# A change to a kernel

A Trainium2 kernel in raw Bass. Each change is traced through the code before it is run; then its result is given, and at the end why.

## The inputs

The reference program's inputs, by name, type and shape:

~~~text
r_items: int32 [2048]
r_users: int32 [2048]
r_history_users: int32 [2048, 100]
L0_rec_item_table: float32 [12500, 128]
L0_rec_user_table: float32 [62500, 128]
L0_rec_W1: float32 [384, 1024]
L0_rec_b1: float32 [1024]
L0_rec_g1: float32 [1024]
L0_rec_be1: float32 [1024]
L0_rec_a1: float32 [1]
L0_rec_W2: float32 [1024, 512]
L0_rec_b2: float32 [512]
L0_rec_g2: float32 [512]
L0_rec_be2: float32 [512]
L0_rec_a2: float32 [1]
L0_rec_W3: float32 [512, 1]
L0_rec_b3: float32 [1]
~~~

## The kernel

This version passes the check below. Parts that the changes do not touch are left out, as marked.

~~~python
import itertools
from contextlib import ExitStack
import concourse.bass as bass
from concourse import mybir
P = 128
F32 = mybir.dt.float32
I32 = mybir.dt.int32
ALU = mybir.AluOpType
ACT = mybir.ActivationFunctionType
AX_X = mybir.AxisListType.X
GROUP = 4
GROUPS = 4
RING = GROUP * GROUPS
MIN_SLOTS = 20
FIRST_SLOTS = RING + 4 * GROUP
TOP = 8
END_PARTS = ((0, 2), (2, 1), (3, 1))
OWN_SLOTS = 5
DICE_EPS = 0.001
BN_EPS = 1e-05
CHUNK = 256
FILLERS = (10, 8)
SIGNED = 6
def recommender_kernel(nc, items, users, history, item_table, user_table, W1, b1, g1, be1, a1,
                       W2, b2, g2, be2, a2, W3, b3, out):
    B, HIST = history.shape
    N_ITEM, D = item_table.shape
    N_USER = user_table.shape[0]
    D_IN, D1 = W1.shape
    D2 = W2.shape[1]
    TILES = B // P
    KX, M1, M2 = D_IN // P, D1 // P, D2 // P
    spans = [(0, P), (P, P)] + [(b, CHUNK) for b in range(CHUNK, B, CHUNK)]
    N_SPANS = len(spans)
    NARROW = 2
    DIRECT = 3
    QUARTER = 4 * P
    Z_DVE = 2
    FIRST = 2 * P
    Z_POOL = 1
    EARLY = 8
    LOW, HIGH = HIST // 2, HIST - MIN_SLOTS
    BINS = HIGH - LOW + 1
    LAST, LAST_ITEM = N_USER - 1, N_ITEM - 1
    SLOTS = TILES * HIST
    COLS = SLOTS + HIST + 2 * RING
    PAIRS = SLOTS // GROUP + TILES + 1
    assert D == P and D_IN == 3 * P and B % CHUNK == 0 and TILES * P == B
    assert CHUNK == 2 * P and N_USER % 2 == 0 and BINS * TILES <= 512 and 2 * TILES * TILES <= 512
    with ExitStack() as ctx:
        def sb(name, shape, dt=F32):
            return ctx.enter_context(nc.sbuf_tensor(name, shape, dt))
        def sem(name):
            return ctx.enter_context(nc.semaphore(name))
        h1 = sb("h1", [P, M1, B])
        w1 = sb("w1", [P, KX, D1])
# ... lines 57 to 59 left out
        WHOSE, OUT = HIST, HIST + 2
        ROW = HIST + 4
# ... lines 62 to 85 left out
        h2 = wide[:, 0:M2 * B].rearrange("p (m b) -> p m b", m=M2)
# ... lines 87 to 126 left out
        tile_slots = sb("tile_slots", [P, TILES], I32)
        ends_f = sb("ends_f", [P, TILES + 1])
        ends = sb("ends", [P, TILES + 1], I32)
        top = sb("top", [P, TOP])
        slot_idx = sb("slot_idx", [P, RING], I32)
        rows = sb("rows", [P, RING, D])
        dev_sq = rows.rearrange("p j d -> p (j d)")
        assert RING * D >= M1 * CHUNK and spans[0][1] + spans[1][1] == CHUNK
        prod = sb("prod", [P, GROUP, D])
        scaled = sb("scaled", [P, GROUP, D])
        ranked = sb("ranked", [P, 2, ROW])
        own = sb("own", [P, 2, D])
        last_row = sb("last_row", [P, D])
        last_item = sb("last_item", [P, D])
        last_prod = sb("last_prod", [P, D])
        last_score = sb("last_score", [P, 1])
        last_weight = sb("last_weight", [P, 1])
        last_scaled = sb("last_scaled", [P, D])
        both_T = sb("both_T", [P, 2 * P])
        pooled_T = sb("pooled_T", [P, P])
        ident = sb("ident", [P, P])
        mean_of1 = sb("mean_of1", [P, P])
        ones = sb("ones", [P, P])
        n_par = 3 * M1 + 4 * M2
        par_rows = sb("par_rows", [n_par, P])
        par = sb("par", [P, n_par])
        alphas = sb("alphas", [P, 2])
        rest = sb("rest", [P, 2])
        over = sb("over", [P, 2])
# ... lines 156 to 166 left out
        scale2 = sb("scale2", [P, M2])
        shift2 = sb("shift2", [P, M2])
# ... lines 169 to 187 left out
        ps = ctx.enter_context(nc.psum_tensor("ps", [P, 8, 512], F32))
# ... lines 189 to 200 left out
        hist_sign = [ps[:, 4 + 2 * i:6 + 2 * i, :].rearrange("p a f -> p (a f)")[:, 0:n_idx // 2] for i in range(2)]
        in_bin = ps[:, 4, 0:BINS * TILES].rearrange("p (c t) -> p c t", t=TILES)
        rows_ps = ps[:, 6, 0:ROW]
        own_ps = ps[:, 7, 0:2 * D]
        filler_ps = ps[:, 7, 3 * P:4 * P]
        par_ps = ps[:, 2, 256:256 + n_par]
        pooled_ps = ps[:, 1, 0:P]
        l1_ps = ps[:, 2:4, :].rearrange("p a (m b) -> p (a m) b", b=P)
        user_now = ps[:, 4, 0:D]
        turn_ps = ps[:, 5, 0:2 * P]
        l2_ps = [ps[:, 2 * i:2 * i + 2, :].rearrange("p a (m b) -> p (a m) b", b=CHUNK) for i in range(2)]
        idle_ps = ps[:, 0, 0:P]
        avg_ps = [ps[:, 4 + 3 * i, 0:CHUNK] for i in range(2)]
        inv_ps = [ps[:, 5, i * CHUNK:(i + 1) * CHUNK] for i in range(2)]
        var_ps = ps[:, 6, 0:CHUNK]
        counted_ps = [ps[:, i, :] for i in range(3)]
        turned_ps = [ps[:, 3 + i, :] for i in range(2)]
        y_ps = ps[:, 0, 0:TILES]
        weighted_ps = [ps[:, i, :] for i in (5, 6, 7, 1, 2)]
        RING_W = 5
# ... lines 221 to 259 left out
        turned = sem("turned")
        both_kept = sem("both_kept")
# ... lines 262 to 274 left out
        multiplied = sem("multiplied")
        dotted = sem("dotted")
        scored = sem("scored")
        slot_scaled = sem("slot_scaled")
        rows_free = sem("rows_free")
        end_scaled = sem("end_scaled")
        end_multiplied = sem("end_multiplied")
        end_dotted = sem("end_dotted")
        end_scored = sem("end_scored")
        slot_summed = sem("slot_summed")
        pooled = sem("pooled")
        pooled_kept = sem("pooled_kept")
        l1_done = sem("l1_done")
        l1_kept = sem("l1_kept")
        stats_done = sem("stats_done")
        passed = sem("passed")
        aggregated = sem("aggregated")
        bn_rooted = [sem(f"bn_rooted{n}") for n in (1, 2)]
        bn_step = [sem(f"bn_step{n}") for n in (1, 2)]
        bn_ready = [sem(f"bn_ready{n}") for n in (1, 2)]
# ... lines 295 to 316 left out
        z_pool = sem("z_pool")
# ... lines 318 to 336 left out
        N_CONSTS = 16
        IDS_FIXED_1, IDS_FIXED_2 = 6, 14
        BINS_READ = 29
        N_FIRST, N_IDENT = 2, 4
        def hold(eng, semaphore, value):
            if not isinstance(value, int):
                eng.wait_ge(semaphore, value)
                eng.sem_inc(passed, 1)
            elif value > 0:
                eng.wait_ge(semaphore, value)
        def end_of(eng, t):
            return eng.value_load(ends[0:1, t + 1:t + 2], min_val=MIN_SLOTS * (t + 1), max_val=HIST * (t + 1))
        def more_of(eng, i):
            return eng.value_load(more[0:1, i:i + 1], min_val=1, max_val=TILES - OWN_SLOTS)
        def chunk(c):
            return slice(spans[c][0], spans[c][0] + spans[c][1])
        def tiles_of(c):
            return range(spans[c][0] // P, (spans[c][0] + spans[c][1]) // P)
        def dev_of(c):
            return dev[c % 3][:, 0:M1 * spans[c][1]]
        def squares_of(c):
            at = M1 * spans[0][1] if c == 1 else 0
            return dev_sq[:, at:at + M1 * spans[c][1]]
        def by_block(flat, m):
            return flat.rearrange("p (m b) -> p m b", m=m)
        def stats_of(c):
            return () if c == 0 else (0, slice(0, CHUNK)) if c == 1 else (c - 1, chunk(c))
        def by_other(c):
            return range(3, M1) if c == 0 else range(0, M1) if c in (2, 4) else range(5, M1) if c == 3 else range(M1 - 2, M1)
        def z_before(q):
            return 0 if q == 0 else 2 * (M2 - Z_DVE) if q == 1 else 2 * (M2 - Z_DVE) + M2 - Z_POOL + (q - 2) * M2
        def others(c):
            return sum(len(by_other(x)) for x in range(1, c + 1))
        block = ctx.enter_context(nc.Block())
        @block.sync
        def _(sp):
# ... lines 373 to 387 left out
            sp.dma_start(bias3[:, :], b3.rearrange("(a b) -> a b", a=1).to_broadcast([P, 1])).then_inc(alphas_loaded, 16)
            sp.dma_start(w1[:, :, :], W1.rearrange("(k p) n -> p k n", p=P)).then_inc(w1_loaded, 16)
            sp.dma_start(w2[:, :, :], W2.rearrange("(k p) n -> p k n", p=P)).then_inc(w2_loaded, 16)
            sp.wait_ge(y_kept, 1)
# ... lines 392 to 394 left out
        def _(pool):
            nc.gpsimd.iota(col_no[:, :], [[1, P]], base=1, channel_multiplier=0,
                           allow_small_or_imprecise_dtypes=True).then_inc(consts_made, 1)
            nc.gpsimd.memset(goes_on[:, :], 1.0).then_inc(consts_made, 1)
            nc.gpsimd.memset(ident[:, :], 0.0).then_inc(consts_made, 1)
            pool.wait_ge(consts_made, N_IDENT - 1)
            nc.gpsimd.affine_select(out=ident[:, :], in_=ident[:, :], compare_op=ALU.not_equal, fill=1.0,
# ... lines 402 to 426 left out
            def set_flags(i):
                pool.wait_ge(prep, (IDS_FIXED_1, IDS_FIXED_2)[i])
                nc.gpsimd.tensor_scalar(people[:, :, OUT + i], ids_fix[:, i * TILES:(i + 1) * TILES], float((LAST, LAST_ITEM)[i]), None,
                                        ALU.is_equal).then_inc(flags_set, 1)
            def gather_own(i, of, idx):
                nc.gpsimd.indirect_dma_start(of, None, (user_table, item_table)[i],
                                             bass.IndirectOffsetOnAxis(idx, 0)).then_inc(own_landed[i], 16)
            for i in range(2):
                pool.wait_ge(own_found, i + 1)
# ... lines 436 to 439 left out
            for i in range(2):
                with pool.Fori(0, more_of(pool, i)) as s:
                    hold(pool, own_moved[i], s + 1)
                    nc.gpsimd.tensor_copy(next_idx[:, i:i + 1], own_idx[:, bass.ds(s + (i * TILES + OWN_SLOTS), 1)]).then_inc(next_found[i], 1)
                    hold(pool, next_found[i], s + 1)
                    gather_own(i, next_row[:, i, :], next_idx[:, i:i + 1])
            def gather(q, j):
                s = q * GROUP + j
                nc.gpsimd.indirect_dma_start(rows[:, s, :], None, user_table,
                                             bass.IndirectOffsetOnAxis(slot_idx[:, s:s + 1], 0)).then_inc(landed[s], 16)
            def relay(q, count):
                for j in range(GROUP):
                    pool.wait_ge(landed[q * GROUP + j], count)
                    pool.sem_inc(arrived, 1)
# ... lines 454 to 474 left out
            pool.sem_inc(stream_over, 1)
            pool.wait_ge(bn_ready[0], 1)
            def normalise(c):
                for k in by_other(c):
                    nc.gpsimd.tensor_scalar(h1[:, k, chunk(c)], h1[:, k, chunk(c)], scale1[:, k:k + 1],
                                            shift1[:, k:k + 1], ALU.mult, ALU.add).then_inc(normed_other, 1)
# ... lines 481 to 494 left out
            for c in range(1, N_SPANS):
                normalise(c)
                if c >= DIRECT:
                    halve_blocks(c)
            pool.wait_ge(whose_kept, TILES)
            for t in range(TILES):
                nc.gpsimd.tensor_scalar(back[:, t, :], col_no[:, :], whose[:, t, 0:1], None, ALU.is_equal).then_inc(backs_made, 1)
                nc.gpsimd.tensor_scalar(at_place[:, t, :], col_no[:, 0:TILES], whose[:, t, 1:2], None,
                                        ALU.is_equal).then_inc(backs_made, 1)
            pool.wait_ge(bn_ready[1], 1)
            k, of = M2 - 1, slice(QUARTER, 2 * QUARTER)
            assert Z_POOL == 1
            nc.gpsimd.tensor_scalar(h2[:, k, of], h2[:, k, of], scale2[:, k:k + 1], shift2[:, k:k + 1],
                                    ALU.mult, ALU.add).then_inc(z_pool, 1)
            for q in range(B // QUARTER - 1):
                for k in range(M2):
                    of = slice(q * QUARTER, (q + 1) * QUARTER)
                    if q == 0 and k < Z_DVE:
                        pool.wait_ge(z_first, Z_DVE + k + 1)
                    elif q == 0:
                        pool.wait_ge(z_normed, M2 - Z_DVE + (k - Z_DVE) + 1)
                    elif q == 1 and k >= M2 - Z_POOL:
                        pool.wait_ge(z_pool, 1)
                    else:
                        pool.wait_ge(z_normed, z_before(q) + k + 1)
                    nc.gpsimd.tensor_scalar(zw[:, k, of], h2[:, k, of], w3c[:, k:k + 1], None, ALU.mult).then_inc(zw_pool, 1)
            pool.wait_ge(backs_made, 2 * TILES)
            for t in range(TILES - 1):
# ... lines 523 to 525 left out
        def _(dve):
# ... lines 527 to 600 left out
            dve.wait_ge(prep, 33)
            def find_places(t, j, of=slice(0, M1)):
                shape = [P, of.stop - of.start, P]
                nc.vector.scalar_tensor_tensor(places[:, of, j, :],
                                               rank.rearrange("p (m j) -> p m j", j=2)[:, of, j].unsqueeze(2).to_broadcast(shape),
                                               -float(t * P), col_no[:, 0:P].unsqueeze(1).to_broadcast(shape),
                                               ALU.add, ALU.is_equal).then_inc(places_found, 1)
            def find_own_places(i, t):
                shape = [P, OWN_SLOTS, P]
                nc.vector.scalar_tensor_tensor(own_places[i], own_rank[:, i, 0:OWN_SLOTS].unsqueeze(2).to_broadcast(shape),
                                               -float(t * P), col_no[:, 0:P].unsqueeze(1).to_broadcast(shape),
                                               ALU.add, ALU.is_equal).then_inc(own_places_found[i], 1)
                with dve.Fori(0, own_more[i]) as s:
                    hold(dve, more_used[i], own_more[i] * t + s + 1)
                    nc.vector.scalar_tensor_tensor(more_places[i][:, :], own_rank[:, i, bass.ds(s + OWN_SLOTS, 1)].to_broadcast([P, P]),
                                                   -float(t * P), col_no[:, 0:P],
                                                   ALU.add, ALU.is_equal).then_inc(more_found[i], 1)
# ... lines 618 to 628 left out
            def find_top(t, before):
                hold(dve, keys_cut, before)
                nc.vector.max(top[:, :], ranked[:, t % 2, 0:HIST]).then_inc(top_found, 1)
            def hand_top(col, before):
                hold(dve, top_found, before + 1)
                nc.vector.tensor_scalar(stream[:, bass.ds(col, TOP)], top[:, :], -1.0, float(LAST), ALU.mult, ALU.add).then_inc(sorted_out, 1)
            def cut_top(t, before):
                hold(dve, sorted_out, before + 1)
                of = ranked[:, t % 2, 0:HIST]
                nc.vector.match_replace(of, top[:, :], of, 0.0).then_inc(keys_cut, 1)
# ... lines 639 to 668 left out
            def slots_of(t):
                return dve.value_load(tile_slots[0:1, t:t + 1], min_val=MIN_SLOTS, max_val=HIST)
            def rounds_of(slots):
                return (slots + (TOP - 1)) >> 3
# ... lines 673 to 693 left out
            def layer1_stats(t):
                dve.wait_ge(l1_kept, M1 * (t + 1))
                for m in range(M1):
                    nc.vector.bn_stats(stats1[:, m, t, :], h1[:, m, t * P:(t + 1) * P]).then_inc(stats_done, 1)
# ... lines 698 to 718 left out
            def weigh_end(g, t, bound):
                for i, (j, n) in enumerate(END_PARTS):
                    hold(dve, arrived, g * GROUP + (j + n))
                    part = bass.ds(g * GROUP + (t * GROUP + j), n)
                    nc.vector.tensor_tensor(prod[:, j:j + n, :], rows[:, bass.ds((g & (GROUPS - 1)) * GROUP + j, n), :],
                                            user_now.unsqueeze(1).to_broadcast([P, n, D]), ALU.mult).then_inc(end_multiplied, 1)
                    dve.wait_ge(end_multiplied, i + 1)
                    nc.vector.tensor_reduce(raw[:, part], prod[:, j:j + n, :], AX_X, ALU.add).then_inc(end_dotted, 1)
                    dve.wait_ge(end_dotted, i + 1)
                    nc.vector.scalar_tensor_tensor(score[:, part], slot_no[:, bass.ds(g * GROUP + j, n)], bound, raw[:, part],
                                                   ALU.is_lt, ALU.mult).then_inc(end_scored, 1)
# ... lines 730 to 764 left out
                def group(r):
                    if isinstance(r, int) and not t:
                        return r
                    return (dve.snap(r + g0) if t else r).with_bounds(max_val=HIST * (t + 1) // GROUP - 1)
# ... lines 769 to 854 left out
            def center(c):
                w = spans[c][1]
                dve.wait_ge(avg_ready, c + 1)
                if c >= 3:
                    dve.wait_ge(dice_done, 2 * (c - 2))
                nc.vector.tensor_tensor(by_block(dev_of(c), M1), h1[:, :, chunk(c)],
                                        avg_ps[c % 2][:, 0:w].unsqueeze(1).to_broadcast([P, M1, w]),
                                        ALU.subtract).then_inc(dev_ready, 1)
            def halve_squares(c, first):
                w = spans[c][1]
                sq = by_block(squares_of(c), M1)
                if first:
                    dve.wait_ge(squared, c)
                    nc.vector.tensor_tensor(sq[:, 0:4, :], sq[:, 0:4, :], sq[:, 4:8, :], ALU.add).then_inc(sq_step, 1)
                else:
                    dve.wait_ge(sq_step, 2 * c - 1)
                    nc.vector.tensor_tensor(sq[:, 0:2, :], sq[:, 0:2, :], sq[:, 2:4, :], ALU.add).then_inc(sq_step, 1)
                    dve.wait_ge(sq_step, 2 * c)
                    dve.wait_ge(var_ready, c)
                    nc.vector.tensor_tensor(sq_sum[:, 0:w], sq[:, 0, :], sq[:, 1, :], ALU.add).then_inc(sq_summed, 1)
            def invert(c):
                w = spans[c][1]
                dve.wait_ge(rooted, c + 1)
                nc.vector.reciprocal(inv_ps[c % 2][:, 0:w], root[c % 2][:, 0:w]).then_inc(inverted, 1)
            def scale(c):
                w = spans[c][1]
                dve.wait_ge(inverted, c + 1)
                m = M1 // 2
                for k in range(0, M1, m):
                    of = by_block(dev_of(c), M1)[:, k:k + m, :]
                    nc.vector.tensor_tensor(of, of, inv_ps[c % 2][:, 0:w].unsqueeze(1).to_broadcast([P, m, w]),
                                            ALU.mult).then_inc(arg_ready, 1)
            def mix(c):
                if c == 0:
                    dve.wait_ge(par_ready, 6)
                for half in (slice(0, 4), slice(4, M1)):
                    dve.wait_ge(gated, 2 * c + half.stop // 4)
                    nc.vector.scalar_tensor_tensor(h1[:, half, chunk(c)], by_block(dev_of(c), M1)[:, half, :], over[:, 0:1],
                                                   h1[:, half, chunk(c)], ALU.add, ALU.mult).then_inc(dice_done, 1)
            def count_chunk(c):
                at, users_at = stats_of(c)
                dve.wait_ge(l2_kept, M2 * (c + 1))
                for k in range(M2):
                    nc.vector.bn_stats(stats2[:, k, at, :], h2[:, k, users_at]).then_inc(l2_stats_done, 1)
# ... lines 899 to 940 left out
            for users_at, k in itertools.product((slice(0, FIRST), slice(FIRST, QUARTER)), range(Z_DVE)):
                of = h2[:, k, users_at]
                nc.vector.tensor_scalar(of, of, scale2[:, k:k + 1], shift2[:, k:k + 1], ALU.mult, ALU.add).then_inc(z_first, 1)
            def count(t):
                dve.wait_ge(z_for_count, t + 1)
                nc.vector.bn_stats(stats3[:, t, :], counted_ps[t % 3]).then_inc(z_counted, 1)
            def aggregate(t):
                dve.wait_ge(z_counted, t + 1)
                nc.vector.bn_aggr(mv3[:, t, :], stats3[:, t, :]).then_inc(bn_step[1], 1)
            def spread(of):
                dve.wait_ge(bn_step[1], M2 + 3 + of.stop)
                nc.vector.tensor_scalar(var2[:, of], mv3[:, of, 1], float(D2), D2 * DICE_EPS,
                                        ALU.mult, ALU.add).then_inc(var2_ready, 1)
            def make_args(of, before):
                dve.wait_ge(inv2_step, before)
                nc.vector.scalar_tensor_tensor(minus_arg[:, of], mv3[:, of, 0], -1.0, inv2[:, of],
                                               ALU.mult, ALU.mult).then_inc(arg2_ready, 1)
            def invert_root(of):
                y, v, x = inv2[:, of], var2[:, of], guess[:, :]
                dve.wait_ge(var2_ready, 2)
                nc.vector.tensor_scalar(y.bitcast(I32), v.bitcast(I32), -0.5, float(0x5f3759df), ALU.mult, ALU.add).then_inc(guessed, 1)
                for i in range(3):
                    dve.wait_ge(guessed, 3 * i + 1)
                    nc.vector.tensor_tensor(x, y, y, ALU.mult).then_inc(guessed, 1)
                    dve.wait_ge(guessed, 3 * i + 2)
                    nc.vector.scalar_tensor_tensor(x, x, -0.5, v, ALU.mult, ALU.mult).then_inc(guessed, 1)
                    dve.wait_ge(guessed, 3 * i + 3)
                    nc.vector.scalar_tensor_tensor(y, x, 1.5, y, ALU.add, ALU.mult).then_inc(guessed if i < 2 else inv2_step, 1)
            def sum_up(t):
                dve.wait_ge(gated2, t + 1)
                dve.wait_ge(z_weighted, t + 1)
                nc.vector.scalar_tensor_tensor(gate[:, t, :], gate[:, t, :], over[:, 1:2], weighted_ps[t % RING_W],
                                               ALU.add, ALU.mult, accum_out=y_sum[:, t:t + 1]).then_inc(y_summed, 1)
# ... lines 974 to 1001 left out
        def _(act):
# ... lines 1003 to 1025 left out
            def keep_rows(t):
                act.wait_ge(rows_placed, t + 1)
                if t >= 2:
                    act.wait_ge(user_kept, t - 1)
                    act.wait_ge(item_set, t - 1)
                nc.scalar.activation(ranked[:, t % 2, :], rows_ps, ACT.Copy).then_inc(tile_kept, 1)
                nc.scalar.activation(whose[:, t, :], rows_ps[:, WHOSE:WHOSE + 2], ACT.Copy).then_inc(whose_kept, 1)
            keep_rows(0)
            act.wait_ge(most_ready, 1)
            for i in range(2):
                with act.Fori(0, more_of(act, i)) as s:
                    hold(act, own_landed[i], s * 16 + (OWN_SLOTS + 1) * 16)
                    nc.scalar.activation(own_rows[i][:, bass.ds(s + OWN_SLOTS, 1), :], next_row[:, i, :], ACT.Copy).then_inc(own_moved[i], 1)
            act.wait_ge(last_loaded, 32)
            act.wait_ge(plan_ready, 1)
            begin = [0]
            def keep_layer1(t, first):
                act.wait_ge(l1_done, 2 * t + first // 4 + 1)
                if t == TILES - 1:
                    act.wait_ge(stats_done, M1 * t + first + 4)
                for m in range(first, first + 4):
                    nc.scalar.activation(h1[:, m, t * P:(t + 1) * P], l1_ps[:, m, :], ACT.Identity,
                                         bias=b1c[:, m:m + 1]).then_inc(l1_kept, 1)
            def scale_rows(g, t, after):
                by_slot = t == TILES - 1 and after is end_scaled
                if not by_slot:
                    hold(act, scored, g + (t + 1))
                for j in range(GROUP):
                    if by_slot:
                        act.wait_ge(end_scored, END_PARTS.index(max(part for part in END_PARTS if part[0] <= j)) + 1)
                    hold(act, slot_summed, g * GROUP + (t * GROUP + j - GROUP + 1 + GROUP))
                    nc.scalar.activation(scaled[:, j, :], rows[:, bass.ds((g & (GROUPS - 1)) * GROUP + j, 1), :], ACT.Copy,
                                         scale=score[:, bass.ds(g * GROUP + (t * GROUP + j), 1)]).then_inc(
                                             slot_scaled if j < GROUP - 1 else after, 1)
            for t in range(TILES):
                begin.append(end_of(act, t))
                g0, g1 = begin[t] >> 2 if t else 0, begin[t + 1] >> 2
                act.wait_ge(last_weighed, t + 1)
                if t:
                    act.wait_ge(pooled, t)
                nc.scalar.activation(last_scaled[:, :], last_row[:, :], ACT.Copy,
                                     scale=last_weight[:, 0:1]).then_inc(last_ready, 1)
                for i in range(3):
                    scale_rows(g0 + i, t, rows_free)
                    if i == 0:
                        act.wait_ge(turned, t + 1)
                        nc.scalar.activation(both_T[:, :], turn_ps, ACT.Copy).then_inc(both_kept, 1)
                    elif t:
                        keep_layer1(t - 1, 4 * i - 4)
                    elif i == 1:
                        keep_rows(1)
                with act.Fori(g0 + 3, g1) as g:
                    scale_rows(g, t, rows_free)
                if t + 2 < TILES:
                    keep_rows(t + 2)
                scale_rows(g1, t, end_scaled)
                if t == 0:
                    act.wait_ge(par_ready, 2)
                act.wait_ge(pooled, t + 1)
                nc.scalar.activation(pooled_T[:, :], pooled_ps, ACT.Copy).then_inc(pooled_kept, 1)
            act.wait_ge(dried, 1)
            nc.scalar.activation(root_dry[:, :], ones[:, 0:1], ACT.Sqrt).then_inc(root_used, 1)
            keep_layer1(TILES - 1, 0)
            keep_layer1(TILES - 1, 4)
            act.wait_ge(aggregated, 1)
            act.wait_ge(slot_no_made, 4)
            nc.scalar.activation(bn_s[:, :], bn_v[:, :], ACT.Sqrt, bias=bn_eps[:, 0:1], scale=2.0 / TILES).then_inc(bn_rooted[0], 1)
            act.wait_ge(bn_ready[0], 1)
            def normalise(c, of=range(M1)):
                for k in of:
                    if k not in by_other(c):
                        nc.scalar.activation(h1[:, k, chunk(c)], h1[:, k, chunk(c)], ACT.Identity,
                                             bias=shift1[:, k:k + 1], scale=scale1[:, k:k + 1]).then_inc(normed_act, 1)
            def take_root(c):
                w = spans[c][1]
                act.wait_ge(var_ready, c + 1)
                if c >= 2:
                    act.wait_ge(inverted, c - 1)
                nc.scalar.activation(root[c % 2][:, 0:w], var_ps[:, 0:w], ACT.Sqrt, bias=var_eps[:, 0:1]).then_inc(rooted, 1)
            def square(c):
                if c > 1:
                    act.wait_ge(sq_summed, c - 1)
                elif c == 0:
                    act.wait_ge(stream_over, 1)
                act.wait_ge(dev_ready, c + 1)
                n = M1 * spans[c][1]
                if c:
                    nc.scalar.activation(squares_of(c), dev_of(c), ACT.Square).then_inc(squared, 1)
                else:
                    for half in (slice(0, n // 2), slice(n // 2, n)):
                        nc.scalar.activation(dev_sq[:, half], dev_of(c)[:, half], ACT.Square).then_inc(first_squared, 1)
            def open_gate(c):
                n = M1 * spans[c][1] // 2
                for k in range(2):
                    act.wait_ge(arg_ready, 2 * c + k + 1)
                    of = dev_of(c)[:, k * n:(k + 1) * n]
                    nc.scalar.activation(of, of, ACT.Sigmoid).then_inc(gated, 1)
            def keep_layer2(c):
                w = spans[c][1]
                for k in range(M2):
                    act.wait_ge(l2_done, 2 * c + k // 2 + 1)
                    nc.scalar.activation(h2[:, k, chunk(c)], l2_ps[c % 2][:, k, 0:w], ACT.Identity,
                                         bias=b2c[:, k:k + 1], scale=rest[:, 0:1]).then_inc(l2_kept, 1)
# ... lines 1129 to 1136 left out
            def load_gates(n):
                act.wait_ge(root_used, n)
                nc.scalar.activation(root_dry[:, :], ones[:, 0:1], ACT.Sigmoid).then_inc(root_used, 1)
# ... lines 1140 to 1159 left out
            nc.scalar.activation(bn_s[:, 0:M2], mv[:, 0:M2, 1], ACT.Sqrt, bias=bn_eps[:, 0:1]).then_inc(bn_rooted[1], 1)
            act.wait_ge(bn_ready[1], 1)
            def normalise_z(k, of):
                nc.scalar.activation(h2[:, k, of], h2[:, k, of], ACT.Identity, bias=shift2[:, k:k + 1],
                                     scale=scale2[:, k:k + 1]).then_inc(z_normed, 1)
            for k in range(Z_DVE, M2):
                normalise_z(k, slice(0, FIRST))
# ... lines 1167 to 1173 left out
            for t in range(TILES):
                if t == 0 or t == EARLY:
                    act.wait_ge(arg2_ready, 1 if t == 0 else 2)
                act.wait_ge(z_turned, t + 1)
                nc.scalar.activation(gate[:, t, :], turned_ps[t % 2], ACT.Sigmoid, bias=minus_arg[:, t:t + 1],
                                     scale=inv2[:, t:t + 1]).then_inc(gated2, 1)
                if t % 2 == 0 and 2 <= t < 2 + 2 * M2:
                    k = t // 2 - 1
                    of = slice(B - QUARTER, B)
                    act.wait_ge(z_normed, z_before(B // QUARTER - 1) + k + 1)
                    nc.scalar.activation(zw[:, k, of], h2[:, k, of], ACT.Copy, scale=w3c[:, k:k + 1]).then_inc(zw_act, 1)
        @block.tensor
        def _(pe):
            pe.wait_ge(consts_made, N_IDENT)
            pe.wait_ge(slots_counted, 2)
            for i in range(2):
                upto = ids_upto[:, (i + 1) * TILES - 1:(i + 1) * TILES]
                mm = nc.tensor.transpose(most_ps[:, i, :], upto, ident[:, :])
            mm.then_inc(most_turned, 1)
            pe.wait_ge(consts_made, N_CONSTS)
            def warm_up(count):
                for _ in range(count):
                    nc.tensor.matmul(filler_ps, ident[:, :], not_before[:, :], start=True, stop=True)
            pe.wait_ge(hist_fixed, 2)
            warm_up(FILLERS[0])
            pe.wait_ge(bins_counted, 1)
            nc.tensor.matmul(bins_ps, ones[:, :], bin_rows[:, :], start=True, stop=True).then_inc(bins_summed, 1)
            nc.tensor.matmul(before_ps, not_before[:, :], bin_rows[:, :], start=True, stop=True).then_inc(bins_summed, 1)
            pe.wait_ge(prep, BINS_READ)
            warm_up(FILLERS[1])
            def place_keys(t, j):
# ... lines 1205 to 1214 left out
                if j == 1:
                    mm.then_inc(rows_placed, 1)
            def place_own(i, t):
                pe.wait_ge(own_places_found[i], t + 1)
                if t == 0:
                    hold(pe, own_moved[i], own_more[i] + 1)
                elif i == 0:
                    pe.wait_ge(user_kept, t)
                    pe.wait_ge(item_set, t)
                of = own_ps[:, i * D:(i + 1) * D]
                def first(s):
                    return nc.tensor.matmul(of, own_places[i][:, s, :], own_rows[i][:, s, :], start=(i == 0 and s == 0),
                                            stop=(i == 1 and s == OWN_SLOTS - 1), skip_group_check=True)
                first(0)
                with pe.Fori(0, own_more[i]) as s:
                    hold(pe, more_found[i], own_more[i] * t + s + 1)
                    nc.tensor.matmul(of, more_places[i][:, :], own_rows[i][:, bass.ds(s + OWN_SLOTS, 1), :], start=False, stop=False,
                                     skip_group_check=True).then_inc(more_used[i], 1)
                for s in range(1, OWN_SLOTS):
                    mm = first(s)
                mm.then_inc(own_placed[i], 1)
            for used in more_used:
                pe.sem_inc(used, 1)
# ... lines 1238 to 1240 left out
            place_keys(0, 1)
            own_more = [more_of(pe, i) for i in range(2)]
            place_own(0, 0)
            pe.wait_ge(par_loaded, 16 * 7)
            nc.tensor.transpose(par_ps, par_rows[:, :], ident[0:n_par, 0:n_par]).then_inc(par_turned, 1)
            place_own(1, 0)
            pe.wait_ge(w1_loaded, 16)
            pe.wait_ge(plan_ready, 1)
            begin = [0]
            pe.sem_inc(slot_summed, GROUP)
            def keep_busy(count):
                for _ in range(count):
                    nc.tensor.matmul(idle_ps, ident[:, :], ident[:, :], start=True, stop=True)
            def layer1_own(t, blocks):
                if blocks.start == 0:
                    pe.wait_ge(both_kept, t + 1)
                if t:
                    pe.wait_ge(l1_kept, M1 * (t - 1) + blocks.stop)
                for m in blocks:
                    for k, of in ((0, P), (2, 0)):
                        nc.tensor.matmul(l1_ps[:, m, :], w1[:, k, m * P:(m + 1) * P], both_T[:, of:of + P],
                                         start=(k == 0 and m == blocks.start), stop=False, skip_group_check=True)
            def layer1_pooled(t):
                pe.wait_ge(pooled_kept, t + 1)
                for m in range(M1):
                    mm = nc.tensor.matmul(l1_ps[:, m, :], w1[:, 1, m * P:(m + 1) * P], pooled_T[:, :],
                                          start=False, stop=True, skip_group_check=True)
                    if m % 4 == 3:
                        mm.then_inc(l1_done, 1)
            def add_rows(g, t, end):
                for j in range(GROUP):
                    if j < GROUP - 1:
                        hold(pe, slot_scaled, g * (GROUP - 1) + (t * (GROUP - 1) + j + 1))
                    elif end:
                        pe.wait_ge(end_scaled, t + 1)
                    else:
                        hold(pe, rows_free, g + 1)
                    nc.tensor.matmul(pooled_ps, scaled[:, j, :], ident[:, :], start=False, stop=False,
                                     skip_group_check=True).then_inc(slot_summed, 1)
            for t in range(TILES):
                begin.append(end_of(pe, t))
                g0, g1 = begin[t] >> 2 if t else 0, begin[t + 1] >> 2
                pe.wait_ge(last_ready, t + 1)
                if t:
                    pe.wait_ge(pooled_kept, t)
                nc.tensor.matmul(pooled_ps, last_scaled[:, :], ident[:, :], start=True, stop=False,
                                 skip_group_check=True)
                add_rows(g0, t, False)
                pe.wait_ge(user_kept, t + 1)
                pe.wait_ge(item_set, t + 1)
                if t:
                    pe.wait_ge(both_kept, t)
                nc.tensor.transpose(turn_ps[:, 0:P], own[:, 0, :], ident[:, :])
                nc.tensor.transpose(turn_ps[:, P:2 * P], own[:, 1, :], ident[:, :]).then_inc(turned, 1)
                if t + 1 < TILES:
                    place_own(0, t + 1)
                if t:
                    layer1_pooled(t - 1)
                add_rows(g0 + 1, t, False)
                if t + 1 < TILES:
                    place_own(1, t + 1)
                if t == 0:
                    place_keys(1, 0)
# ... lines 1304 to 1310 left out
                    place_keys(2, 0)
                layer1_own(t, range(4, M1))
                with pe.Fori(g0 + 4, g1) as g:
                    add_rows(g, t, False)
                if t + 2 < TILES:
                    place_keys(t + 2, 1)
                if t == TILES - 1:
                    keep_busy(8)
                add_rows(g1, t, True)
                pe.wait_ge(slot_summed, g1 * GROUP + (t * GROUP + 2 * GROUP))
                pe.sem_inc(pooled, 1)
            layer1_pooled(TILES - 1)
            keep_busy(20)
            pe.wait_ge(w2_loaded, 16)
            pe.wait_ge(slot_no_made, 4)
            pe.wait_ge(l1_kept, M1 * TILES)
            def product(c, o):
                w = spans[c][1]
                if o == 0 and c >= 2:
                    pe.wait_ge(l2_kept, M2 * (c - 1))
                for k in range(M1):
                    if o == 0 and k % 4 == 0:
                        pe.wait_ge(dice_done, 2 * c + k // 4 + 1)
                    mm = nc.tensor.matmul(l2_ps[c % 2][:, o, 0:w], w2[:, k, o * P:(o + 1) * P], h1[:, k, chunk(c)],
                                          start=(k == 0), stop=(k == M1 - 1))
                if o % 2:
                    mm.then_inc(l2_done, 1)
            def average(c, blocks):
                w = spans[c][1]
                if c >= 2:
                    pe.wait_ge(dev_ready, c - 1)
                for k in blocks:
                    if k in by_other(c):
                        pe.wait_ge(normed_other if c else normed_first, (others(c - 1) if c else 0) + k - by_other(c).start + 1)
                    else:
                        pe.wait_ge(normed_act, sum(M1 - len(by_other(x)) for x in range(c)) + k + 1)
                    mm = nc.tensor.matmul(avg_ps[c % 2][:, 0:w], mean_of1[:, :], h1[:, k, chunk(c)],
                                          start=(k == 0), stop=(k == M1 - 1))
                if blocks.stop == M1:
                    mm.then_inc(avg_ready, 1)
            def average_sum(c):
                pe.wait_ge(dev_ready, c - 1)
                pe.wait_ge(col_summed, c - DIRECT + 1)
                nc.tensor.matmul(avg_ps[c % 2][:, 0:spans[c][1]], mean_of1[:, :], col_sum[:, 0:spans[c][1]],
                                 start=True, stop=True).then_inc(avg_ready, 1)
            def variance(c):
                w = spans[c][1]
                if c:
                    pe.wait_ge(rooted, c)
                    pe.wait_ge(sq_summed, c)
                    mm = nc.tensor.matmul(var_ps[:, 0:w], ones[:, :], sq_sum[:, 0:w], start=True, stop=True)
                else:
                    for k in range(M1):
                        if k % 4 == 0:
                            pe.wait_ge(first_squared, k // 4 + 1)
                        mm = nc.tensor.matmul(var_ps[:, 0:w], ones[:, :], squares_of(c)[:, k * w:(k + 1) * w],
                                              start=(k == 0), stop=(k == M1 - 1))
                mm.then_inc(var_ready, 1)
            average(0, range(M1))
            average(1, range(M1))
            variance(0)
            average(2, range(M1))
            product(0, 0)
            variance(1)
            for o in range(1, M2):
                product(0, o)
            product(1, 0)
            variance(2)
            product(1, 1)
            product(1, 2)
            average_sum(3)
            product(1, 3)
            for c in range(2, N_SPANS):
                product(c, 0)
                if c + 1 < N_SPANS:
                    variance(c + 1)
                product(c, 1)
                if c + 2 < N_SPANS:
                    average_sum(c + 2)
                product(c, 2)
                product(c, 3)
            def turn_to_count(t):
                if t * P == FIRST:
                    pe.wait_ge(z_first, 2 * Z_DVE)
                    pe.wait_ge(z_normed, z_before(1))
                elif t == 0:
                    pe.wait_ge(z_first, Z_DVE)
                    pe.wait_ge(z_normed, M2 - Z_DVE)
                elif t % (QUARTER // P) == 0:
                    if t * P == QUARTER:
                        pe.wait_ge(z_pool, Z_POOL)
                    pe.wait_ge(z_normed, z_before(t * P // QUARTER + 1))
                if t >= 3:
                    pe.wait_ge(z_counted, t - 2)
                for k in range(M2):
                    mm = nc.tensor.transpose(counted_ps[t % 3][:, k * P:(k + 1) * P], h2[:, k, t * P:(t + 1) * P], ident[:, :])
                mm.then_inc(z_for_count, 1)
            def turn(t):
                if t >= 2:
                    pe.wait_ge(gated2, t - 1)
                for k in range(M2):
                    mm = nc.tensor.transpose(turned_ps[t % 2][:, k * P:(k + 1) * P], h2[:, k, t * P:(t + 1) * P], ident[:, :])
                mm.then_inc(z_turned, 1)
            def turn_weighted(t):
                if t * P < B - QUARTER:
                    pe.wait_ge(zw_pool, M2 * (t * P // QUARTER + 1))
                else:
                    pe.wait_ge(zw_act, M2)
                if t >= RING_W:
                    pe.wait_ge(y_summed, t - RING_W + 1)
                elif t >= 3:
                    pe.wait_ge(z_counted, max(u for u in range(TILES) if u % 3 == t - 2) + 1)
                for k in range(M2):
                    mm = nc.tensor.transpose(weighted_ps[t % RING_W][:, k * P:(k + 1) * P], zw[:, k, t * P:(t + 1) * P], ident[:, :])
                mm.then_inc(z_weighted, 1)
            def move_home(t):
                if t < TILES - 1:
                    pe.wait_ge(y_moved, t + 1)
                else:
                    pe.wait_ge(last_moved, 1)
                mm = nc.tensor.matmul(y_ps, back[:, t, :], y_placed[:, t, :], start=(t == 0), stop=(t == TILES - 1),
                                      skip_group_check=True)
                if t == TILES - 1:
                    mm.then_inc(y_home, 1)
            pe.wait_ge(l2_kept, M2 * (N_SPANS - 1))
            for _ in range(18):
                nc.tensor.matmul(counted_ps[2][:, 0:P], ident[:, :], ident[:, :], start=True, stop=True)
            pe.wait_ge(l2_kept, M2 * N_SPANS)
            for t in range(TILES - 4):
                turn_to_count(t)
            turn(0)
            turn(1)
            for t in range(TILES - 4, TILES - 1):
                turn_to_count(t)
            turn_weighted(0)
            turn_to_count(TILES - 1)
            for t in range(1, RING_W):
                turn_weighted(t)
                if t < 3:
                    turn(t + 1)
            for t in range(4, TILES):
                turn(t)
# ... lines 1453 to 1460 left out
_INS = ['r_items', 'r_users', 'r_history_users', 'L0_rec_item_table', 'L0_rec_user_table', 'L0_rec_W1', 'L0_rec_b1',
        'L0_rec_g1', 'L0_rec_be1', 'L0_rec_a1', 'L0_rec_W2', 'L0_rec_b2', 'L0_rec_g2', 'L0_rec_be2', 'L0_rec_a2',
        'L0_rec_W3', 'L0_rec_b3']
_OUTS = [((2048, 1), 'float32')]
def kernel(**inputs):
# ... lines 1466 to 1471 left out
    for name in _INS:
        a = _np.ascontiguousarray(inputs[name])
        arrays[f"in_{name}_dram"] = a
        args.append(nc.dram_tensor(f"in_{name}_dram", a.shape, _mybir.dt.from_np(a.dtype), kind="ExternalInput").ap())
    for i, (shape, dtype) in enumerate(_OUTS):
        dt = _mybir.dt.from_np(_np.dtype(dtype))
        args.append(nc.dram_tensor(f"out_{i}_dram", shape, dt, kind="ExternalOutput").ap())
# ... lines 1479 to 1483 left out
~~~

## The check

Each version is built for the chip and then run in the instruction-level simulator with its race detector on. The run must end, and the outputs must be finite and agree with the reference within bounds. A version can fail by a data race, a semaphore race, a deadlock, NaN or inf, wrong values, a read of memory that it has not written, or a refusal by the build. The simulator fills memory that was never written with NaN and refuses most reads of bytes that still belong to an earlier tile. The race detector takes semaphore waits and drains, with what follows from them, as order. Queue order serves between TensorE's matmuls and transposes, except in the row-tile case below; on another engine it does not order a compute instruction's write after an earlier compute instruction's read, whatever the distance. It also counts as data races, when nothing orders them, two engines on one PSUM bank and 32-partition quadrant, reads included; two matmuls from different row tiles of one tiling mode into one bank and quadrant; and two Pool instructions in which different Q7 cores both read or both write the same 16 partitions, the cores being counted from each operand's start partition. A wait on an engine's compute instruction covers its earlier compute instructions. Most reads of SBUF or PSUM bytes last written under another tensor's name are refused, padding included.

## Change 1, to the kernel above

~~~diff
--- before.py
+++ after.py
@@ -133,7 +133,7 @@
         dev_sq = rows.rearrange("p j d -> p (j d)")
         assert RING * D >= M1 * CHUNK and spans[0][1] + spans[1][1] == CHUNK
         prod = sb("prod", [P, GROUP, D])
-        scaled = sb("scaled", [P, GROUP, D])
+        scaled = sb("scaled", [P, GROUPS * GROUP, D])
         ranked = sb("ranked", [P, 2, ROW])
         own = sb("own", [P, 2, D])
         last_row = sb("last_row", [P, D])
@@ -142,8 +142,8 @@
         last_score = sb("last_score", [P, 1])
         last_weight = sb("last_weight", [P, 1])
         last_scaled = sb("last_scaled", [P, D])
-        both_T = sb("both_T", [P, 2 * P])
-        pooled_T = sb("pooled_T", [P, P])
+        turned_T = sb("turned_T", [P, 3 * P])
+        pooled_rows = sb("pooled_rows", [P, P])
         ident = sb("ident", [P, P])
         mean_of1 = sb("mean_of1", [P, P])
         ones = sb("ones", [P, P])
@@ -207,7 +207,7 @@
         pooled_ps = ps[:, 1, 0:P]
         l1_ps = ps[:, 2:4, :].rearrange("p a (m b) -> p (a m) b", b=P)
         user_now = ps[:, 4, 0:D]
-        turn_ps = ps[:, 5, 0:2 * P]
+        turn_ps = ps[:, 5, 0:3 * P]
         l2_ps = [ps[:, 2 * i:2 * i + 2, :].rearrange("p a (m b) -> p (a m) b", b=CHUNK) for i in range(2)]
         idle_ps = ps[:, 0, 0:P]
         avg_ps = [ps[:, 4 + 3 * i, 0:CHUNK] for i in range(2)]
@@ -281,7 +281,7 @@
         end_multiplied = sem("end_multiplied")
         end_dotted = sem("end_dotted")
         end_scored = sem("end_scored")
-        slot_summed = sem("slot_summed")
+        pair_summed = sem("pair_summed")
         pooled = sem("pooled")
         pooled_kept = sem("pooled_kept")
         l1_done = sem("l1_done")
@@ -501,11 +501,6 @@
                 nc.gpsimd.tensor_scalar(back[:, t, :], col_no[:, :], whose[:, t, 0:1], None, ALU.is_equal).then_inc(backs_made, 1)
                 nc.gpsimd.tensor_scalar(at_place[:, t, :], col_no[:, 0:TILES], whose[:, t, 1:2], None,
                                         ALU.is_equal).then_inc(backs_made, 1)
-            pool.wait_ge(bn_ready[1], 1)
-            k, of = M2 - 1, slice(QUARTER, 2 * QUARTER)
-            assert Z_POOL == 1
-            nc.gpsimd.tensor_scalar(h2[:, k, of], h2[:, k, of], scale2[:, k:k + 1], shift2[:, k:k + 1],
-                                    ALU.mult, ALU.add).then_inc(z_pool, 1)
             for q in range(B // QUARTER - 1):
                 for k in range(M2):
                     of = slice(q * QUARTER, (q + 1) * QUARTER)
@@ -1053,8 +1048,9 @@
                 for j in range(GROUP):
                     if by_slot:
                         act.wait_ge(end_scored, END_PARTS.index(max(part for part in END_PARTS if part[0] <= j)) + 1)
-                    hold(act, slot_summed, g * GROUP + (t * GROUP + j - GROUP + 1 + GROUP))
-                    nc.scalar.activation(scaled[:, j, :], rows[:, bass.ds((g & (GROUPS - 1)) * GROUP + j, 1), :], ACT.Copy,
+                    if j == 0:
+                        hold(act, pair_summed, g + (t + 1))
+                    nc.scalar.activation(scaled[:, bass.ds(((g + t) & (GROUPS - 1)) * GROUP + j, 1), :], rows[:, bass.ds((g & (GROUPS - 1)) * GROUP + j, 1), :], ACT.Copy,
                                          scale=score[:, bass.ds(g * GROUP + (t * GROUP + j), 1)]).then_inc(
                                              slot_scaled if j < GROUP - 1 else after, 1)
             for t in range(TILES):
@@ -1069,7 +1065,8 @@
                     scale_rows(g0 + i, t, rows_free)
                     if i == 0:
                         act.wait_ge(turned, t + 1)
-                        nc.scalar.activation(both_T[:, :], turn_ps, ACT.Copy).then_inc(both_kept, 1)
+                        of = slice(0, 3 * P if t else 2 * P)
+                        nc.scalar.activation(turned_T[:, of], turn_ps[:, of], ACT.Copy).then_inc(both_kept, 1)
                     elif t:
                         keep_layer1(t - 1, 4 * i - 4)
                     elif i == 1:
@@ -1082,7 +1079,10 @@
                 if t == 0:
                     act.wait_ge(par_ready, 2)
                 act.wait_ge(pooled, t + 1)
-                nc.scalar.activation(pooled_T[:, :], pooled_ps, ACT.Copy).then_inc(pooled_kept, 1)
+                nc.scalar.activation(pooled_rows[:, :], pooled_ps, ACT.Copy).then_inc(pooled_kept, 1)
+            act.wait_ge(turned, TILES + 1)
+            of = slice(2 * P, 3 * P)
+            nc.scalar.activation(turned_T[:, of], turn_ps[:, of], ACT.Copy).then_inc(both_kept, 1)
             act.wait_ge(dried, 1)
             nc.scalar.activation(root_dry[:, :], ones[:, 0:1], ACT.Sqrt).then_inc(root_used, 1)
             keep_layer1(TILES - 1, 0)
@@ -1247,7 +1247,7 @@
             pe.wait_ge(w1_loaded, 16)
             pe.wait_ge(plan_ready, 1)
             begin = [0]
-            pe.sem_inc(slot_summed, GROUP)
+            pe.sem_inc(pair_summed, GROUPS)
             def keep_busy(count):
                 for _ in range(count):
                     nc.tensor.matmul(idle_ps, ident[:, :], ident[:, :], start=True, stop=True)
@@ -1258,12 +1258,12 @@
                     pe.wait_ge(l1_kept, M1 * (t - 1) + blocks.stop)
                 for m in blocks:
                     for k, of in ((0, P), (2, 0)):
-                        nc.tensor.matmul(l1_ps[:, m, :], w1[:, k, m * P:(m + 1) * P], both_T[:, of:of + P],
+                        nc.tensor.matmul(l1_ps[:, m, :], w1[:, k, m * P:(m + 1) * P], turned_T[:, of:of + P],
                                          start=(k == 0 and m == blocks.start), stop=False, skip_group_check=True)
             def layer1_pooled(t):
-                pe.wait_ge(pooled_kept, t + 1)
+                pe.wait_ge(both_kept, t + 2)
                 for m in range(M1):
-                    mm = nc.tensor.matmul(l1_ps[:, m, :], w1[:, 1, m * P:(m + 1) * P], pooled_T[:, :],
+                    mm = nc.tensor.matmul(l1_ps[:, m, :], w1[:, 1, m * P:(m + 1) * P], turned_T[:, 2 * P:3 * P],
                                           start=False, stop=True, skip_group_check=True)
                     if m % 4 == 3:
                         mm.then_inc(l1_done, 1)
@@ -1275,15 +1275,16 @@
                         pe.wait_ge(end_scaled, t + 1)
                     else:
                         hold(pe, rows_free, g + 1)
-                    nc.tensor.matmul(pooled_ps, scaled[:, j, :], ident[:, :], start=False, stop=False,
-                                     skip_group_check=True).then_inc(slot_summed, 1)
+                    mm = nc.tensor.matmul(pooled_ps, ident[:, :], scaled[:, bass.ds(((g + t) & (GROUPS - 1)) * GROUP + j, 1), :], start=False, stop=False,
+                                          skip_group_check=True)
+                mm.then_inc(pair_summed, 1)
             for t in range(TILES):
                 begin.append(end_of(pe, t))
                 g0, g1 = begin[t] >> 2 if t else 0, begin[t + 1] >> 2
                 pe.wait_ge(last_ready, t + 1)
                 if t:
                     pe.wait_ge(pooled_kept, t)
-                nc.tensor.matmul(pooled_ps, last_scaled[:, :], ident[:, :], start=True, stop=False,
+                nc.tensor.matmul(pooled_ps, ident[:, :], last_scaled[:, :], start=True, stop=False,
                                  skip_group_check=True)
                 add_rows(g0, t, False)
                 pe.wait_ge(user_kept, t + 1)
@@ -1291,7 +1292,10 @@
                 if t:
                     pe.wait_ge(both_kept, t)
                 nc.tensor.transpose(turn_ps[:, 0:P], own[:, 0, :], ident[:, :])
-                nc.tensor.transpose(turn_ps[:, P:2 * P], own[:, 1, :], ident[:, :]).then_inc(turned, 1)
+                mm = nc.tensor.transpose(turn_ps[:, P:2 * P], own[:, 1, :], ident[:, :])
+                if t:
+                    mm = nc.tensor.transpose(turn_ps[:, 2 * P:3 * P], pooled_rows[:, :], ident[:, :])
+                mm.then_inc(turned, 1)
                 if t + 1 < TILES:
                     place_own(0, t + 1)
                 if t:
@@ -1317,8 +1321,10 @@
                 if t == TILES - 1:
                     keep_busy(8)
                 add_rows(g1, t, True)
-                pe.wait_ge(slot_summed, g1 * GROUP + (t * GROUP + 2 * GROUP))
+                pe.wait_ge(pair_summed, g1 + (t + 1 + GROUPS))
                 pe.sem_inc(pooled, 1)
+            pe.wait_ge(pooled_kept, TILES)
+            nc.tensor.transpose(turn_ps[:, 2 * P:3 * P], pooled_rows[:, :], ident[:, :]).then_inc(turned, 1)
             layer1_pooled(TILES - 1)
             keep_busy(20)
             pe.wait_ge(w2_loaded, 16)
@@ -1374,12 +1380,11 @@
             variance(1)
             for o in range(1, M2):
                 product(0, o)
+            average_sum(3)
             product(1, 0)
             variance(2)
-            product(1, 1)
-            product(1, 2)
-            average_sum(3)
-            product(1, 3)
+            for o in range(1, M2):
+                product(1, o)
             for c in range(2, N_SPANS):
                 product(c, 0)
                 if c + 1 < N_SPANS:
~~~

### Trace

1. The diff, hunk by hunk.
- `scaled` grows from 4 to 16 slots of D.
- `both_T` becomes `turned_T` [P, 3P], and `pooled_T` becomes `pooled_rows`.
- `turn_ps` widens to 384 columns of bank 5.
- `slot_summed` becomes `pair_summed`, counted once per group.
- On Pool, the wait on `bn_ready[1]` and the `tensor_scalar` on `h2[:, M2-1, 512:1024]` with `.then_inc(z_pool, 1)` are removed.
- On ScalarE, `scale_rows` holds once per group and indexes a ring. The turn copy takes 2P or 3P columns. `pooled_rows` is kept, and a last copy of 2P:3P is added.
- On TensorE, the initial increment is GROUPS, `layer1_own` and `layer1_pooled` read `turned_T`, and `layer1_pooled` waits on `both_kept`.
- Also on TensorE, `add_rows` and the `last_scaled` matmul swap operands, a third transpose is added, a final transpose follows the loop, and `average_sum(3)` moves before `product(1, 0)`.

2. Ring of `scaled`. ScalarE writes slots `((g + t) & 3) * 4 + j` after `hold(act, pair_summed, g + (t + 1))`. With n = g + t numbering the groups, n = 0 needs 1 and the initial value is 4. n = 3 needs 4. n = 4 needs 5, so group 0 has been summed, and it used the same slots. A middle group n = 50 needs 51, so groups 0 to 46 are summed and slot group 2 (46 & 3 = 2, 50 & 3 = 2) is free. Does n skip at a tile boundary? Tile t ends at g1 with n = g1 + t, and the next tile begins at g1 with n = g1 + t + 1. It is consecutive. The close of a tile waits for `g1 + (t + 1 + GROUPS)`, which is exactly 4 + n + 1. The increment sits on the last matmul of the group, and matmuls complete in program order.

3. Are the data in `scaled` ready? `add_rows` still waits on `slot_scaled`, `end_scaled` or `rows_free` for each j, which are the completion increments of the matching activations. The index expression is the same on both engines. The moving operand is [128,128] fp32 in SBUF and the output is 128 columns in one bank, which is legal.

4. Orientation. `matmul(pooled_ps, ident, scaled)` gives `ident.T @ scaled`, so rows are users. Layer 1 needs features on partitions. The transpose of `pooled_rows` into `turn_ps[:, 2P:3P]` supplies that, and `turned_T[:, 2P:3P]` carries it. The accumulation group is opened by `start=True` on the `last_scaled` matmul, so the numbers hold.

5. `turned_T` counts. At t = 0 only 2P columns are written, and `of` limits the copy, so unwritten PSUM columns are not read. At t = 1 TensorE transposes tile 0's pooled rows after `pe.wait_ge(pooled_kept, t)`. ScalarE copies 3P after `turned` 2, which makes `both_kept` 2. `layer1_pooled(0)` waits for `both_kept` 2. At t = 15, `layer1_pooled(14)` waits for 16. After the loop the extra transpose makes `turned` 17, the extra copy makes `both_kept` 17, and `layer1_pooled(15)` waits for 17. ScalarE waits `turned, TILES + 1` = 17. The counts agree.

6. Overwrites. ScalarE rewrites `turned_T` for tile t after `turned` t + 1, whose transpose follows the earlier tile's layer 1 matmuls on TensorE. It rewrites `pooled_rows` after `pooled` t + 1, having already waited on `turned` t + 1, which covers the transpose that read the rows. The final transpose into bank 5 waits on `pooled_kept` 16, later on ScalarE than its last copy out of bank 5. These close.

7. Space. `scaled` adds 12 * 128 * 4 = 6144 bytes per partition and the third block adds 512. The total cannot be formed, because many allocations are left out.

8. Moved `average_sum(3)`. It waits `dev_ready` 2 and `col_summed` 1. Bank 7's previous reader is `center(1)`, covered by `dev_ready` 2. Does `col_summed` need `variance(2)`, now issued later? That depends on the left-out ScalarE order and the partly hidden `halve_blocks`, so it stays open.

9. Removed Pool block. Who increments `z_pool` now? The only printed increment was the deleted `.then_inc(z_pool, 1)`. The semaphore's name is still created, and `Z_POOL = 1` is unchanged. Two waits remain. Pool has `elif q == 1 and k >= M2 - Z_POOL: pool.wait_ge(z_pool, 1)`. TensorE has `if t * P == QUARTER: pe.wait_ge(z_pool, Z_POOL)`.

10. Could an unseen line supply the increment? No hunk adds one, and all left-out lines are the same in both versions. Had a second increment existed, the old wait for 1 could have been met without the Pool block, so different increments could meet it. The passing version rules that out. `z_before(2)` = 2*(4-2) + 4 - 1 = 7 likewise still leaves one block of the second quarter to someone other than the `z_normed` producer, so ScalarE was not given the block either.

11. Follow Pool. With M2 = 4 and q = 0, k = 0 and 1 wait `z_first` 3 and 4, and k = 2 and 3 wait `z_normed` 3 and 4. With q = 1, k = 0 to 2 wait `z_normed` 5, 6 and 7. At k = 3 Pool waits for `z_pool` 1 with the semaphore at 0. Pool stops there, with `zw_pool` at 7.

12. Follow TensorE. TILES = 16, so `turn_to_count(0)` to `(3)` run. At t = 4, t * P = 512 = QUARTER, so TensorE waits for `z_pool` 1. It stops too, and `z_for_count` stays at 4. `count(4)` on VectorE then waits for 5, so `arg2_ready`, the gates and the output never arrive.

13. Does the lost wait on `bn_ready[1]` matter by itself? The following multiplies wait on `z_first` or `z_normed`, whose producers use `scale2` and so follow the statistics. It adds no earlier fault. No bytes of the unnormalised block are read, because both readers sit behind the dead wait.

14. Weighing. The ring, the transposes and the renamed counters close. The open placement of `average_sum(3)` could at worst also stall. The certain fault is that `z_pool` is never raised while Pool and TensorE both wait for it, whatever the schedule. An exhausted SBUF is the only rival that would come sooner, and nothing printed shows it. The forecast is a deadlock.

Verdict before the run: it deadlocks (chance of passing: 3 in 100).

### Result

The version deadlocked.

~~~text
DeadlockException: Deadlock detected!
simulate(): machine quiescent with 23 timeline(s) still parked — deadlock:
  core 0 I-16464: parked on SemWait { wait: SyncWait { sync_type: semaphore, id: 231, ant_name: Some("var2_ready"), wait_mode: sem_ge_imm, wait_value: Some(1), wait_reg: None }, receive_overhead_ns: 8 }
  core 0 I-24651: parked on SemWait { wait: SyncWait { sync_type: semaphore, id: 223, ant_name: Some("z_pool"), wait_mode: sem_ge_imm, wait_value: Some(1), wait_reg: None }, receive_overhead_ns: 12 }
  core 0 I-558: parked on SemWait { wait: SyncWait { sync_type: semaphore, id: 223, ant_name: Some("z_pool"), wait_mode: sem_ge_imm, wait_value: Some(1), wait_reg: None }, receive_overhead_ns: 35 }
  core 0 I-71: parked on SemWait { wait: SyncWait { sync_type: semaphore, id: 241, ant_name: Some("y_kept"), wait_mode: sem_ge_imm, wait_value: Some(1), wait_reg: None }, receive_overhead_ns: 0 }
  core 0 I-7901: parked on SemWait { wait: SyncWait { sync_type: semaphore, id: 226, ant_name: Some("z_for_count"), wait_mode: sem_ge_imm, wait_value: Some(5), wait_reg: None }, receive_overhead_ns: 7 }
[cut]
~~~

## Trying a fix

Steps 9, 11 and 12 of the trace found this fault. I-24651 and I-558 are parked on `z_pool` at 1, its two printed waits; I-7901 wants `z_for_count` at 5, the follow-on in `count(4)`. The message is cut. The repair restores the Pool block, since it also normalises those `h2` columns.

~~~diff
--- before.py
+++ after.py
@@ -502,4 +502,9 @@
                 nc.gpsimd.tensor_scalar(at_place[:, t, :], col_no[:, 0:TILES], whose[:, t, 1:2], None,
                                         ALU.is_equal).then_inc(backs_made, 1)
+            pool.wait_ge(bn_ready[1], 1)
+            k, of = M2 - 1, slice(QUARTER, 2 * QUARTER)
+            assert Z_POOL == 1
+            nc.gpsimd.tensor_scalar(h2[:, k, of], h2[:, k, of], scale2[:, k:k + 1], shift2[:, k:k + 1],
+                                    ALU.mult, ALU.add).then_inc(z_pool, 1)
             for q in range(B // QUARTER - 1):
                 for k in range(M2):
~~~

The restored `tensor_scalar` normalises the last block of the second quarter and raises `z_pool` to 1, which both waits need. It follows `bn_ready[1]`, as in the passing version, and adds no space. The failed run already reached the second normalisation, so the ring, the transposes and the moved `average_sum(3)` did not stall. What remains is a race or a wrong value that the deadlock hid; the counts recomputed for `turned_T` and `pooled_rows` show none. Chance of passing: 93 in 100.

The patched version passed the check.

The run confirms that `z_pool` was the only fault that the check met: the ring, the transposes and the moved `average_sum(3)` pass with the block restored, though the patched version was not run on a chip. The patch cures the fault. It gives up one part of the change, the removal of Pool's multiply-add. VectorE, after its `z_first` blocks, could perhaps normalise this block and raise `z_pool` instead; that variant was not run.

## Why change 1 failed

The rule comes from the code: a `wait_ge` ends only when increments bring the semaphore to its value. Before the change Pool's own multiply-add, in queue ahead of the `zw` loop, raised `z_pool` after `bn_ready[1]`, and so ordered both readers after the normalised block.

A chip would be harmed too. The Trainium skill's "Debugging Trainium Hangs" names unsatisfiable semaphore waits as a usual cause of a hang.

The trace in hindsight. The forecast was right, by the real cause. Step 9 decided it by asking who still raises `z_pool`; steps 11 and 12 followed both waits.

Step 10 claimed too much when it said that the passing version rules out a second increment. One ordered after the old waits, or after the Pool block's own increment, would have been safe there. The two waits parked on `z_pool` show what the forecast needed: no other increment reaches them. Step 7 left the space total open, and the run shows that the version builds. Step 8 left the moved `average_sum(3)` open; the patched version keeps that move, the wider `scaled` and `turned_T`, and passes, so none of them is a fault there.

To carry over. When a change deletes a block that ends in `.then_inc`, list every remaining wait on that semaphore and find who now raises it, including waits on other engines.
